# A change to a kernel

A Trainium2 kernel in raw Bass. Each change is traced through the code before it is run; then its result is given, and at the end why.

## The inputs

From the reference program:

~~~python
kernel_name = 'mk_seq_preln_d4_jaxref_r8_15c01c'
~~~

The reference program's inputs, by name, type and shape:

~~~text
L0_attn_x: float32 [8, 512, 128]
L0_attn_norm_w: float32 [128]
L0_attn_in_proj_w: float32 [512, 128]
L0_attn_out_proj_w: float32 [128, 256]
L0_attn_conv_w_f: float32 [256, 1, 4]
L0_attn_conv_b_f: float32 [256]
L0_attn_xproj_w_f: float32 [40, 256]
L0_attn_dtproj_w_f: float32 [256, 8]
L0_attn_dtproj_b_f: float32 [256]
L0_attn_A_log_f: float32 [256, 16]
L0_attn_D_f: float32 [256]
L0_attn_conv_w_b: float32 [256, 1, 4]
L0_attn_conv_b_b: float32 [256]
L0_attn_xproj_w_b: float32 [40, 256]
L0_attn_dtproj_w_b: float32 [256, 8]
L0_attn_dtproj_b_b: float32 [256]
L0_attn_A_log_b: float32 [256, 16]
L0_attn_D_b: float32 [256]
L0_ffn_gate_w: float32 [16, 128]
L0_ffn_gate_b: float32 [16]
L0_ffn_We1: float32 [16, 128, 64]
L0_ffn_be1: float32 [16, 64]
L0_ffn_We2: float32 [16, 64, 128]
L0_ffn_be2: float32 [16, 128]
L0_ffn_We3: float32 [16, 128, 64]
L0_ffn_be3: float32 [16, 64]
L0_ffn_ws1: float32 [128, 128]
L0_ffn_bs1: float32 [128]
L0_ffn_ws2: float32 [128, 128]
L0_ffn_bs2: float32 [128]
L0_ffn_ws3: float32 [128, 128]
L0_ffn_bs3: float32 [128]
L1_attn_Wq: float32 [128, 1024]
L1_attn_Wk: float32 [128, 1024]
L1_attn_Wv: float32 [128, 1024]
L1_attn_Wo: float32 [1024, 128]
L1_attn_rel_bias_table: float32 [32, 16]
L1_ffn_W: float32 [128, 128]
L1_ffn_b: float32 [128]
L1_ffn_R: float32 [8, 128]
L1_ffn_A: float32 [8, 16, 128]
L1_ffn_B: float32 [8, 128, 16]
L2_attn_W_qkv: float32 [384, 128]
L2_attn_W_o: float32 [128, 128]
L2_ffn_Wq: float32 [128, 128]
L2_ffn_bq: float32 [128]
L2_ffn_Wk: float32 [128, 128]
L2_ffn_bk: float32 [128]
L2_ffn_Wv: float32 [128, 128]
L2_ffn_bv: float32 [128]
L2_ffn_Wo: float32 [128, 128]
L2_ffn_bo: float32 [128]
L2_ffn_Wg: float32 [128, 8]
L2_ffn_bg: float32 [8]
L2_ffn_W1: float32 [8, 128, 512]
L2_ffn_b1: float32 [8, 512]
L2_ffn_W2: float32 [8, 512, 128]
L2_ffn_b2: float32 [8, 128]
L2_ffn_g1: float32 [128]
L2_ffn_be1: float32 [128]
L2_ffn_g2: float32 [128]
L2_ffn_be2: float32 [128]
L3_attn_W_qkv: float32 [384, 128]
L3_attn_W_o: float32 [128, 128]
L3_attn_W_LTM: float32 [16, 8, 8]
L3_attn_V_gs: float32 [16]
L3_attn_V_T0: float32 [16]
L3_attn_beta_tau: float32 [16]
L3_attn_beta_gm: float32 [16]
L3_attn_C_ch: float32 [16]
L3_attn_gamma: float32 [16]
L3_attn_alpha_ppd: float32 [1]
L3_attn_IC_threshold: float32 [1]
L3_ffn_Wg: float32 [8, 128]
L3_ffn_W1: float32 [8, 256, 128]
L3_ffn_b1: float32 [8, 256]
L3_ffn_A1: float32 [8, 16, 128]
L3_ffn_B1: float32 [8, 256, 16]
L3_ffn_W2: float32 [8, 128, 256]
L3_ffn_b2: float32 [8, 128]
L3_ffn_A2: float32 [8, 16, 256]
L3_ffn_B2: float32 [8, 128, 16]
L3_ffn_W3: float32 [8, 256, 128]
L3_ffn_b3: float32 [8, 256]
L3_ffn_A3: float32 [8, 16, 128]
L3_ffn_B3: float32 [8, 256, 16]
~~~

## The kernel

This version passes the check below. Parts that the changes do not touch are left out, as marked.

~~~python
from contextlib import ExitStack
import numpy as np
import concourse.bass as bass
from concourse import mybir
ALU = mybir.AluOpType
ACT = mybir.ActivationFunctionType
F32 = mybir.dt.float32
BF16 = mybir.dt.bfloat16
AX = mybir.AxisListType
P = 128
D = 128
SEQ = 512
NJ = SEQ // P
# ... lines 14 to 17 left out
NS = 16
# ... lines 19 to 21 left out
H = 16
DK = 64
TW = SEQ + P * (NJ - 1)
HD = 8
# ... lines 26 to 31 stand in the diff
E3, HID = 8, 256
NG = H * HD * HD // P
class Chain:
    def __init__(self, eng, sem):
        self.eng, self.sem, self.n = eng, sem, 0
    def __call__(self, ins):
        self.n += 1
        ins.then_inc(self.sem, 1)
        self.eng.wait_ge(self.sem, self.n)
def bass_mk_seq(nc, x, cols_f, cols_b, wf, wb, lora, lora_cols, onehot, table, out):
    top = ExitStack()
    def sbt(c, name, shape, dt=F32):
        return c.enter_context(nc.sbuf_tensor(name, shape, dt))
    WF = sbt(top, "WF", [P, wf.shape[1]])
    WB = sbt(top, "WB", [P, wb.shape[1]], BF16)
    def W(name, p=P):
        o, n = cols_f[name]
        return WF[0:p, o:o + n]
    def WBF(name, p=P):
        o, n = cols_b[name]
        return WB[0:p, o:o + n]
    X = sbt(top, "X", [P, NJ, D])
    XN = sbt(top, "XN", [P, NJ, D])
    XT = sbt(top, "XT", [P, SEQ])
# ... lines 56 to 62 stand in the diff
    tiles = "p (j d) -> p j d"
    class Stage:
        def __init__(self, name):
            self.name, self.ctx, self.sems = name, ExitStack(), {}
        def __enter__(self):
            return self
        def sb(self, name, shape, dt=F32, scope=None):
            return sbt(scope or self.ctx, f"{self.name}_{name}", shape, dt)
        def sem(self, name):
# ... lines 72 to 78 stand in the diff
                def _(sp):
                    for s in sems:
                        sp.sem_clear(s)
            self.ctx.close()
    def bc(ap, shape):
        return ap.to_broadcast(shape)
    def norm_tiles(st, tag, src, dst, dst_t, rms=False, gain_t=None, gain=None, shift=None, extra=None,
                   transposed=True):
        ch, normed = st.sem(f"{tag}_chain"), st.sem(f"{tag}_normed")
        turned, evac = st.sem(f"{tag}_turned"), st.sem(f"{tag}_evac")
        shifted, rooted = st.sem(f"{tag}_shifted"), st.sem(f"{tag}_rooted")
        sq = XT if rms else None
        with nc.Block() as block:
            @block.gpsimd
            def _(pool):
                pool.wait_ge(shifted, 1)
                nc.gpsimd.tensor_tensor(rstd[:, :], rstd[:, :], W("minus_half")[:, 0:NJ], ALU.pow).then_inc(rooted, 1)
            @block.vector
            def _(dve):
# ... lines 98 to 113 left out
                for j in range(NJ):
                    if rms:
                        ins = nc.vector.tensor_scalar(dst[:, j, :], src[:, j, :], rstd[:, j:j + 1], None, ALU.mult)
                    else:
                        ins = nc.vector.tensor_scalar(dst[:, j, :], src[:, j, :], mv[:, j, 0:1], rstd[:, j:j + 1],
                                                      ALU.subtract, ALU.mult)
                    if gain is not None:
                        link(ins)
                        link(nc.vector.tensor_tensor(dst[:, j, :], dst[:, j, :], gain, ALU.mult))
                        ins = nc.vector.tensor_tensor(dst[:, j, :], dst[:, j, :], shift, ALU.add)
                    ins.then_inc(normed, 1)
# ... lines 125 to 127 left out
            if transposed:
                @block.tensor
                def _(pe):
                    for j in range(NJ):
                        pe.wait_ge(normed, j + 1)
                        nc.tensor.transpose(PS[7][:, j * P:(j + 1) * P], dst[:, j, :], ident).then_inc(turned, 1)
                @block.scalar
                def _(act):
                    act.wait_ge(turned, NJ)
                    if gain_t is not None:
                        nc.scalar.activation(dst_t[:, :], PS[7][:, :], ACT.Copy, scale=gain_t).then_inc(evac, 1)
                    else:
                        nc.scalar.copy(dst_t[:, :], PS[7][:, :]).then_inc(evac, 1)
    def top2_mask(link, s, mask, E, big1, big2, rank):
        n = NJ * E * E
        a = big1[:, 0:n].rearrange("p (j g o) -> p j g o", j=NJ, g=E)
# ... lines 144 to 150 stand in the diff
        link(nc.vector.tensor_tensor(a, a, b, ALU.add))
        link(nc.vector.tensor_reduce(rank, a, AX.X, ALU.add))
        link(nc.vector.tensor_scalar(mask, rank, 2.0, None, ALU.is_lt))
    def gates(st, src_t, w_gate, E, comb, comb_t, bias=None, grouped_bias=None, eps=None):
        lg, ex, mask = st.sb("lg", [P, NJ, E]), st.sb("ex", [P, NJ, E]), st.sb("mask", [P, NJ, E])
        m1, t4 = st.sb("m1", [P, NJ]), st.sb("t4", [P, 6, NJ, 4])
        big1, big2 = st.sb("cmp1", [P, NJ * E * E]), st.sb("cmp2", [P, NJ * E * E])
        rank = st.sb("rank", [P, NJ, E])
        ch, logits, shifted = st.sem("gchain"), st.sem("logits"), st.sem("shifted")
        exped, combed, turned, evac = st.sem("exped"), st.sem("combed"), st.sem("gturned"), st.sem("gevac")
        with nc.Block() as block:
            @block.tensor
            def _(pe):
                for j in range(NJ):
                    last = nc.tensor.matmul(PS[0][:, j * E:(j + 1) * E], src_t[:, j * P:(j + 1) * P], w_gate,
                                            start=True, stop=True)
                last.then_inc(logits, 1)
                pe.wait_ge(combed, 1)
                for j in range(NJ):
                    last = nc.tensor.transpose(PS[1][0:E, j * P:(j + 1) * P], comb[:, j, :], ident)
                last.then_inc(turned, 1)
            @block.scalar
            def _(act):
                act.wait_ge(shifted, 1)
                nc.scalar.activation(ex[:, :, :], lg[:, :, :], ACT.Exp).then_inc(exped, 1)
                act.wait_ge(turned, 1)
                nc.scalar.copy(comb_t[0:E, :], PS[1][0:E, :]).then_inc(evac, 1)
            @block.vector
            def _(dve):
# ... lines 180 to 194 left out
                if grouped_bias is not None:
# ... lines 196 to 210 left out
                    score = lg
                top2_mask(link, score[:, :, :], mask[:, :, :], E, big1, big2, rank[:, :, :])
                if eps is None:
                    V.tensor_tensor(comb[:, :, :], ex[:, :, :], mask[:, :, :], ALU.mult).then_inc(combed, 1)
                else:
                    link(V.tensor_tensor(ex[:, :, :], ex[:, :, :], mask[:, :, :], ALU.mult))
                    link(V.tensor_reduce(m1[:, :], ex[:, :, :], AX.X, ALU.add))
                    if eps:
                        link(V.tensor_scalar(m1[:, :], m1[:, :], eps, None, ALU.add))
                    link(V.reciprocal(m1[:, :], m1[:, :]))
                    V.tensor_tensor(comb[:, :, :], ex[:, :, :], bc(m1[:, :].unsqueeze(2), [P, NJ, E]),
                                    ALU.mult).then_inc(combed, 1)
    def attention(st, scores, vals, dv, O, causal=False, bias_of=None, evac_act=lambda u: u % 2,
# ... lines 224 to 234 stand in the diff
        n_act = [0]
        n_dve = [0]
        for u in range(U):
            n_act.append(n_act[-1] + bool(evac_act(u)))
            n_dve.append(n_dve[-1] + (not evac_act(u)))
        def keys(u):
            return P * (u % NJ + 1) if causal else SEQ
# ... lines 242 to 248 left out
        with nc.Block() as block:
# ... lines 250 to 286 left out
            def _(dve):
                link = Chain(dve, ch)
                for s in range(U + 5):
                    if s < U:
# ... lines 291 to 297 left out
                        else:
                            nc.vector.tensor_reduce(nmax[:, s:s + 1], PS[s % NS_][:, 0:keys(s)], AX.X, ALU.max,
                                                    negate=True).then_inc(maxed, 1)
# ... lines 301 to 304 left out
                    if u >= 0 and u % NJ == NJ - 1:
                        h = u // NJ
                        dve.wait_ge(weighed, u + 1)
                        r = rden[:, h % 2, :]
                        link(nc.vector.reciprocal(r, out_ps(h)[:, :, dv]))
                        nc.vector.tensor_tensor(O[:, :, h * dv:(h + 1) * dv], out_ps(h)[:, :, 0:dv],
                                                bc(r.unsqueeze(2), [P, NJ, dv]), ALU.mult).then_inc(normed, 1)
            @block.scalar
            def _(act):
                for s in range(U + 3):
                    if act_ahead is not None and s < U:
                        act_ahead(act, s)
                    if s < U:
                        act.wait_ge(maxed, s + 1)
                        if s >= NP_:
                            act.wait_ge(turned, s - NP_ + 1)
                        src = biased[:, s % NS_, :] if bias_of else PS[s % NS_][:, 0:keys(s)]
                        nc.scalar.activation(prob[:, s % NP_, 0:keys(s)], src, ACT.Exp, bias=nmax[:, s:s + 1],
                                             scale=-1.0 if bias_of else 1.0).then_inc(exped, 1)
# ... lines 324 to 329 stand in the diff
        ach, line, lined, stored = st.sem("ach"), st.sem("line"), st.sem("lined"), st.sem("stored")
        LO = st.sb("LO", [R1, lora.shape[1]])
        OH = st.sb("OH", [32, 1024])
        TB = st.sb("TB", [32, H])
        LN = st.sb("LN", [H, 1024])
        def lo(name):
# ... lines 336 to 364 left out
            def _(pe):
                pe.wait_ge(ld_x, 48)
                for i in range(2):
                    nc.tensor.matmul(PS[6 + i][0:H, :], TB[:, :], OH[:, i * 512:(i + 1) * 512],
                                     start=True, stop=True).then_inc(line, 1)
                for i, (a, b, w) in enumerate(jobs()):
                    if i >= 4:
                        pe.wait_ge(folded, i - 3)
                    nc.tensor.matmul(PS[i % 4][:, 0:w.shape[1]], a, b, start=True, stop=True).then_inc(fold, 1)
# ... lines 374 to 387 left out
            def _(act):
                act.wait_ge(ld, 128)
                nc.scalar.activation(W("A"), W("A"), ACT.Exp).then_inc(ach, 1)
        T = {n: st.sb(f"m_{n}", [P, NG]) for n in ("v", "a", "e", "l", "sp", "g", "t", "c", "u")}
# ... lines 392 to 397 left out
                def link(ins):
                    ins.then_inc(dv, 1)
                    n[0] += 1
                    dve.wait_ge(dv, n[0])
# ... lines 402 to 437 left out
    with nc.Fori(0, x.shape[0]) as b:
        with Stage("mamba") as st:
            got = st.sem("got")
            with nc.Block() as block:
                @block.sync
                def _(sp):
                    sp.dma_start(X[:, :, :], one(xs, b)).then_inc(got, 16)
                    sp.wait_ge(got, 16)
# ... lines 446 to 463 left out
                def _(pe):
                    for e in range(2 * ND):
                        nc.tensor.matmul(PS[e][:, :], W("in_T")[:, e * P:(e + 1) * P], XT[:, :],
                                         start=True, stop=True).then_inc(pr, 1)
# ... lines 468 to 480 left out
                def _(pool):
                    nc.gpsimd.memset(xi[:, :, :, 0:PAD], 0.0).then_inc(zr, 1)
                    nc.gpsimd.memset(dts[:, :, :], 1.0).then_inc(zr, 1)
                    for t in range(ND):
                        pool.wait_ge(xid, t + 1)
                        nc.gpsimd.tensor_copy(xi[:, 1, t, PAD:], xi[:, 0, t, SEQ + PAD - 1:PAD - 1:-1]).then_inc(rch, 1)
# ... lines 487 to 567 left out
                def _(pool):
                    for i in range(2 * ND):
                        pool.wait_ge(dd, i + 1)
                        nc.gpsimd.tensor_tensor(du[:, i // ND, i % ND, :], delta[:, i // ND, i % ND, :],
                                                xc[:, i // ND, i % ND, :], ALU.mult).then_inc(dud, 1)
# ... lines 573 to 580 left out
            bcast, c_cp, dec, drv = st.sem("bcast"), st.sem("c_cp"), st.sem("dec"), st.sem("drv")
            scn, rd, acc, yev = st.sem("scn"), st.sem("rd"), st.sem("acc"), st.sem("yev")
            ych, outp = st.sem("ych"), st.sem("outp")
            with nc.Block() as block:
                @block.tensor
                def _(pe):
                    def spread(m):
                        d, n = m // NS, m % NS
# ... lines 589 to 597 stand in the diff
                        if m + 1 < 2 * NS:
                            spread(m + 1)
                        d, n = m // NS, m % NS
                        for t in range(ND):
                            u = m * ND + t
                            pe.wait_ge(rd, u + 1)
                            nc.tensor.matmul(PS[4 + 2 * d + t][:, :], ident, read[:, u % R, :],
                                             start=(n == 0), stop=(n == NS - 1)).then_inc(acc, 1)
# ... lines 606 to 612 left out
                def _(act):
                    for m in range(2 * NS):
# ... lines 615 to 618 left out
                        nc.scalar.copy(c_all[:, m % 2, :], PS[2 + m % 2][:, :]).then_inc(c_cp, 1)
# ... lines 620 to 627 left out
                def _(dve):
# ... lines 629 to 648 left out
                    for t in range(ND):
                        V.scalar_tensor_tensor(ysum[:, t, :], xc[:, 0, t, :], W("D")[:, t:t + 1], PS[4 + t][:, :],
                                               ALU.mult, ALU.add)
                        link(V.scalar_tensor_tensor(xc[:, 1, t, :], xc[:, 1, t, :], W("D")[:, ND + t:ND + t + 1],
                                                    PS[6 + t][:, :], ALU.mult, ALU.add))
                        link(V.tensor_tensor(ysum[:, t, :], ysum[:, t, :], xc[:, 1, t, ::-1], ALU.add))
                        ins = V.scalar_tensor_tensor(ysum[:, t, :], ysum[:, t, :], 0.5, zs[:, t, :], ALU.mult, ALU.mult)
                    ins.then_inc(yev, 1)
# ... lines 657 to 659 left out
                def _(pool):
                    for u in range(UN):
                        m = u // ND
                        pool.wait_ge(scn, u + 1)
                        pool.wait_ge(c_cp, m + 1)
                        if u >= R:
                            pool.wait_ge(acc, u - R + 1)
                        nc.gpsimd.tensor_tensor(read[:, u % R, :], state[:, u % R, :], c_all[:, m % 2, :],
                                                ALU.mult).then_inc(rd, 1)
        with Stage("moe0") as st:
            norm_tiles(st, "ln", X, XN, XT)
# ... lines 671 to 676 stand in the diff
            with nc.Block() as block:
                @block.tensor
                def _(pe):
# ... lines 680 to 686 left out
                    for r in range(NP0):
                        if r >= 2:
                            pe.wait_ge(gated, r - 1)
                        k = 3 * (r % 2)
                        nc.tensor.matmul(PS[k][:, :], W("We1")[:, r * P:(r + 1) * P], XT[:, :], start=True, stop=True)
# ... lines 692 to 698 stand in the diff
                            down(r - 1)
                    down(NP0 - 1)
                    for j in range(NJ):
                        last = nc.tensor.matmul(PS[6][:, j * D:(j + 1) * D], comb_t[:, j * P:(j + 1) * P],
                                                W("be2", E0), start=False, stop=(j == NJ - 1), skip_group_check=True)
                    last.then_inc(used, 1)
                @block.scalar
                def _(act):
                    for r in range(NP0):
                        act.wait_ge(hid, r + 1)
                        if r >= 2:
                            act.wait_ge(gated, r - 1)
                        nc.scalar.activation(s1[:, r % 2, :], PS[3 * (r % 2)][:, :], ACT.Silu,
                                             bias=W("be1")[:, r:r + 1]).then_inc(act1, 1)
                @block.vector
                def _(dve):
                    link = Chain(dve, ch)
                    V = nc.vector
                    for r in range(NP0):
# ... lines 718 to 721 left out
                        ins = V.scalar_tensor_tensor(g[:, r % 2, :], PS[k + 1][:, :], W("be3")[:, r:r + 1],
                                                     s1[:, r % 2, :], ALU.add, ALU.mult)
                        if r < NP0 - 1:
                            link(ins)
                            ins = V.tensor_tensor(g[:, r % 2, :], g[:, r % 2, :], PS[k + 2][:, :], ALU.mult)
# ... lines 727 to 732 left out
            vals = st.sb("vals", [P, NJ, H, DK + 1])
            O = st.sb("O", [P, NJ, H * DK])
            qk = st.sb("qk", [P, 2, 2, SEQ])
# ... lines 736 to 739 left out
                def _(pe):
                    for i in range(2 * NJ):
                        j, c = i // 2, i % 2
                        if i >= 4:
                            pe.wait_ge(vc, i - 3)
                        nc.tensor.matmul(PS[i % 4][:, :], XT[:, j * P:(j + 1) * P], W("Wv")[:, c * 512:(c + 1) * 512],
                                         start=True, stop=True).then_inc(vp, 1)
                @block.gpsimd
                def _(pool):
                    nc.gpsimd.memset(vals[:, :, :, DK], 1.0)
                @block.scalar
                def _(act):
                    for i in range(2 * NJ):
                        j, c = i // 2, i % 2
                        act.wait_ge(vp, i + 1)
                        nc.scalar.copy(vals[:, j, c * 8:(c + 1) * 8, 0:DK],
                                       PS[i % 4][:, :].rearrange("p (h v) -> p h v", v=DK)).then_inc(vc, 1)
# ... lines 757 to 760 left out
                def _(sp):
                    for h in range(H):
                        if h >= 2:
                            sp.wait_ge(st.sems["maxed"], NJ * (h - 1))
                        line = bias_dram[h:h + 1, :]
                        src = bass.AP(line.tensor, line.offset, [[1, P], [1, TW]])
                        sp.dma_start(toep[:, h % 2, :], src).then_inc(toep_ld[h % 2], 16)
# ... lines 768 to 799 left out
            ot = st.sb("ot", [P, 2, SEQ])
# ... lines 801 to 822 left out
                def _(act):
                    for c in range(NC1):
                        act.wait_ge(tn, c + 1)
                        if c >= 2:
                            act.wait_ge(dn, c - 1)
                        nc.scalar.copy(ot[:, c % 2, :].rearrange("p (j t) -> p j t", j=NJ)[:, :, ::-1],
                                       PS[c % 2][:, :].rearrange("p (j t) -> p j t", j=NJ)).then_inc(ev, 1)
                @block.vector
                def _(dve):
                    dve.wait_ge(dn, NC1)
                    nc.vector.tensor_tensor(X[:, :, :], X[:, :, :], PS[4][:, :].rearrange(tiles, j=NJ), ALU.add)
        with Stage("lora1") as st:
            norm_tiles(st, "ln", X, XN, XT)
            comb, comb_t = st.sb("comb", [P, NJ, E1]), st.sb("comb_t", [E1, SEQ])
# ... lines 837 to 839 left out
            with nc.Block() as block:
# ... lines 841 to 858 left out
                def _(dve):
# ... lines 860 to 867 left out
                    link(nc.vector.tensor_tensor(X[:, :, :], X[:, :, :], bc(W("b_1").unsqueeze(1), [P, NJ, D]), ALU.add))
                    dve.wait_ge(dn, 1)
                    nc.vector.tensor_tensor(X[:, :, :], X[:, :, :], PS[2][:, :].rearrange(tiles, j=NJ), ALU.add)
                @block.scalar
                def _(act):
# ... lines 873 to 898 stand in the diff
                        view = parts[i][:, :, :].rearrange("p (j r) s -> p j (r s)", j=NJ)
# ... lines 900 to 906 stand in the diff
                            last.then_inc(tn, 1)
                            n += 1
                @block.scalar
                def _(act):
                    for j in range(NJ if bias is None else 0):
                        act.wait_ge(pj, j + 1)
                        nc.scalar.copy(qkv[:, j, :], PS[j][:, 0:2 * D]).then_inc(qcp, 1)
                        nc.scalar.copy(vals[:, j, :, 0:HD],
                                       PS[j][:, 2 * D:3 * D].rearrange("p (h v) -> p h v", v=HD)).then_inc(vcp, 1)
                    n = 0
                    for i in range(2):
                        for r in range(H // 2):
                            act.wait_ge(tn, n + 1)
                            nc.scalar.copy(turned[i][:, r, :], PS[4 + n % 4][:, 0:SEQ // 2].bitcast(BF16)).then_inc(ev, 1)
                            n += 1
                @block.vector
                def _(dve):
                    V = nc.vector
                    link = Chain(dve, ch)
                    if bias is None:
                        dve.wait_ge(qcp, NJ)
# ... lines 928 to 942 left out
                    shape = [P, NJ, 2 * H, HD // 2]
# ... lines 944 to 954 left out
                    for i, slots in enumerate((((0, 1, 2), (3, 4), (5,)), ((0, 3, 5), (1, 4), (2,)))):
                        left = rot[:, :, i * D:(i + 1) * D]
                        flat = left.rearrange("p j (h f) -> p j h f", f=HD)
                        part = parts[i][:, :, :].rearrange("p (j h) s -> p j h s", j=NJ)
                        for lvl, where in enumerate(slots):
                            first = part[:, :, :, where[0] * HD:(where[0] + 1) * HD]
                            if lvl == 2:
                                V.tensor_copy(first, flat).then_inc(ready, 1)
                                continue
                            link(V.tensor_copy(first, flat))
# ... lines 965 to 980 stand in the diff
            with nc.Block() as block:
                @block.tensor
                def _(pe):
                    for j in range(NJ):
                        last = nc.tensor.transpose(PS[0][:, j * P:(j + 1) * P], O[:, j, :], ident)
                    last.then_inc(tn, 1)
                    pe.wait_ge(ev, 1)
                    for j in range(NJ):
                        last = nc.tensor.matmul(PS[1][:, j * P:(j + 1) * P], ot[:, j * P:(j + 1) * P], w_o,
                                                start=True, stop=True)
                    last.then_inc(dn, 1)
                @block.scalar
                def _(act):
                    act.wait_ge(tn, 1)
                    nc.scalar.copy(ot[:, :], PS[0][:, :]).then_inc(ev, 1)
                @block.vector
                def _(dve):
                    link = Chain(dve, ch)
                    if bias is not None:
                        link(nc.vector.tensor_tensor(add_to[:, :, :], add_to[:, :, :], bc(bias.unsqueeze(1), [P, NJ, D]), ALU.add))
                    dve.wait_ge(dn, 1)
                    nc.vector.tensor_tensor(add_to[:, :, :], add_to[:, :, :], PS[1][:, :].rearrange(tiles, j=NJ), ALU.add)
        with Stage("attn2") as st:
            norm_tiles(st, "ln", X, XN, XT)
            O = st.sb("O", [P, NJ, D])
# ... lines 1006 to 1079 left out
                O = st.sb("O", [P, NJ, D])
# ... lines 1081 to 1083 left out
            comb, comb_t = st0.sb("comb", [P, NJ, E2]), st0.sb("comb_t", [E2, SEQ])
# ... lines 1085 to 1089 left out
        with Stage("memory") as st:
            norm_tiles(st, "ln", X, XN, XT)
            qkv = st.sb("qkv", [P, NJ, 3 * D])
# ... lines 1093 to 1095 left out
            qkv_t = st.sb("qkv_t", [P, 3, SEQ])
            pj, cp, ch, kn, tn, ev, vsh, vrt = (st.sem(n) for n in ("pj", "cp", "ch", "kn", "tn", "ev", "vsh", "vrt"))
            with nc.Block() as block:
                @block.gpsimd
                def _(pool):
                    pool.wait_ge(vsh, 1)
                    nc.gpsimd.tensor_tensor(var[:, :], var[:, :], W("minus_half"), ALU.pow).then_inc(vrt, 1)
# ... lines 1103 to 1116 left out
                def _(act):
                    for j in range(NJ):
                        act.wait_ge(pj, j + 1)
                        nc.scalar.copy(qkv[:, j, :], PS[j][:, 0:3 * D]).then_inc(cp, 1)
                    for n, i in enumerate((0, 2, 1)):
                        act.wait_ge(tn, n + 1)
                        nc.scalar.copy(qkv_t[:, i, :], PS[4 + n][:, :]).then_inc(ev, 1)
                @block.vector
                def _(dve):
# ... lines 1126 to 1130 left out
                    shape = [P, NJ, H, HD]
# ... lines 1132 to 1138 left out
                    V.tensor_scalar(var[:, :], var[:, :], 1.0 / HD, EPS, ALU.mult, ALU.add).then_inc(vsh, 1)
                    dve.wait_ge(vrt, 1)
                    V.tensor_tensor(k, k, bc(var_v.unsqueeze(3), shape), ALU.mult).then_inc(kn, 1)
# ... lines 1142 to 1144 left out
            red = st.sb("red", [P, 2, SEQ])
            yt = st.sb("yt", [P, SEQ])
            reps, vd, hd, sd, gd, summed, yev, dn = (st.sem(n) for n in ("reps", "vd", "hd", "sd", "gd", "summed", "yev", "dn"))
            with nc.Block() as block:
                @block.tensor
# ... lines 1150 to 1164 stand in the diff
                    total(NG - 1)
                    pe.wait_ge(yev, 1)
                    for j in range(NJ):
# ... lines 1168 to 1170 left out
                def _(act):
# ... lines 1172 to 1177 left out
                    act.wait_ge(summed, NG)
                    nc.scalar.copy(yt[:, :], PS[6][:, :]).then_inc(yev, 1)
                @block.vector
                def _(dve):
                    V = nc.vector
                    for g in range(NG):
# ... lines 1184 to 1187 left out
                        V.tensor_tensor_scan(mem[:, g % 2, :], bc(W("ret")[:, g:g + 1], [P, SEQ]), heb[:, g % 2, :], 0.0,
                                             ALU.mult, ALU.add).then_inc(sd, 1)
                        dve.wait_ge(sd, g + 1)
# ... lines 1191 to 1196 left out
        with Stage("moe3") as st:
            norm_tiles(st, "ln", X, XN, XT)
            comb, comb_t = st.sb("comb", [P, NJ, E3]), st.sb("comb_t", [E3, SEQ])
# ... lines 1200 to 1202 left out
            written = st.sem("written")
            with nc.Block() as block:
                @block.sync
                def _(sp):
                    sp.dma_start(one(ys, b), X[:, :, :]).then_inc(written, 16)
                    sp.wait_ge(written, 16)
# ... lines 1209 to 1237 stand in the diff
    nb = 16
    out = (rel > 0).astype(np.int32) * nb
    rp = np.abs(rel)
    large = 8 + (np.log(np.maximum(rp, 1).astype(np.float32) / np.float32(8)) / np.float32(np.log(128 / 8)) * np.float32(8)).astype(np.int32)
    out = out + np.where(rp < 8, rp, np.minimum(large, nb - 1))
    return (np.arange(32)[:, None] == out[None]).astype(np.float32)
def kernel(**inputs):
# ... lines 1245 to 1250 left out
    def pack(items, index, rows, dtype=np.float32):
        at, parts = 0, []
        for name, a in items:
            a = np.asarray(a)
            a = a.reshape(a.shape[0], -1)
            full = np.zeros((rows, a.shape[1]), dtype)
# ... lines 1257 to 1261 left out
    def rows(v):
# ... lines 1263 to 1318 left out
~~~

## The check

Each version is built for the chip and then run in the instruction-level simulator with its race detector on. The run must end, and the outputs must be finite and agree with the reference within bounds. A version can fail by a data race, a semaphore race, a deadlock, NaN or inf, wrong values, a read of memory that it has not written, or a refusal by the build. The simulator fills memory that was never written with NaN and refuses most reads of bytes that still belong to an earlier tile.

## Change 1, to the kernel above

~~~diff
--- before.py
+++ after.py
@@ -26,6 +26,9 @@
 HS = 64
 SPLITS = 6
 SK = SPLITS * HD
+SM = SK + 3
+VW = 32
+GH = 4
 E0, INTER = 16, 64
 E1, R1 = 8, 16
 E2, FF = 8, 512
@@ -56,7 +59,8 @@
     stats = sbt(top, "stats", [P, NJ, 6])
     mv = sbt(top, "mv", [P, NJ, 2])
     rstd = sbt(top, "rstd", [P, NJ])
-    PS = [top.enter_context(nc.psum_tensor(f"PS{i}", [P, 512], F32)) for i in range(8)]
+    BANKS = top.enter_context(nc.psum_tensor("BANKS", [P, 8, 512], F32))
+    PS = [BANKS[:, i, :] for i in range(8)]
     ident = W("ident")
     ident_b = WBF("ident_b")
     bias_dram = nc.dram_tensor("bias_line", [H, 1024], F32, kind="Internal").ap()
@@ -72,7 +76,9 @@
             s = self.ctx.enter_context(nc.semaphore(f"{self.name}_{name}"))
             self.sems[name] = s
             return s
-        def __exit__(self, *_):
+        def __exit__(self, failed, *_):
+            if failed:
+                return
             sems = list(self.sems.values())
             with nc.Block() as block:
                 @block.sync
@@ -144,7 +150,7 @@
         b = big2[:, 0:n].rearrange("p (j g o) -> p j g o", j=NJ, g=E)
         other = bc(s.unsqueeze(2), [P, NJ, E, E])
         own = bc(s.unsqueeze(3), [P, NJ, E, E])
-        tri = W(f"tri{E}").rearrange("p (g o) -> p g o", g=E)
+        tri = WBF(f"tri{E}").rearrange("p (g o) -> p g o", g=E)
         nc.vector.tensor_tensor(a, other, own, ALU.is_gt)
         link(nc.vector.tensor_tensor(b, other, own, ALU.is_equal))
         link(nc.vector.tensor_tensor(b, b, bc(tri.unsqueeze(1), [P, NJ, E, E]), ALU.mult))
@@ -224,11 +230,12 @@
                   loads=None, pe_ahead=None, act_ahead=None):
         U = H * NJ
         NS_, NP_, NT_ = 3, 3, 2
-        prob = st.sb("prob", [P, NP_, SEQ])
-        probt = st.sb("probt", [P, NT_, SEQ])
-        biased = st.sb("biased", [P, NS_, SEQ]) if bias_of else None
-        nmax = st.sb("nmax", [P, U])
-        rden = st.sb("rden", [P, 2, NJ])
+        short = ExitStack()
+        prob = st.sb("prob", [P, NP_, SEQ], scope=short)
+        probt = st.sb("probt", [P, NT_, SEQ], scope=short)
+        biased = st.sb("biased", [P, NS_, SEQ], scope=short) if bias_of else None
+        nmax = st.sb("nmax", [P, U], scope=short)
+        rden = st.sb("rden", [P, 2, NJ], scope=short)
         scored, maxed, exped = st.sem("scored"), st.sem("maxed"), st.sem("exped_p")
         turned, evac_d, evac_a = st.sem("turned_p"), st.sem("evac_d"), st.sem("evac_a")
         weighed, normed, ch = st.sem("weighed"), st.sem("head_normed"), st.sem("achain")
@@ -324,6 +331,157 @@
                     u = s - 2
                     if 0 <= u < U and evac_act(u):
                         evac(act, nc.scalar.copy, evac_a, u)
+        short.close()
+    def head8_attention(st, parts_q, turned, vals, causal, O):
+        NGR = H // GH
+        PER = 2 * NJ
+        LAG = PER + 2
+        RING = 3
+        PR = 4
+        held = ExitStack()
+        qm = st.sb("qm", [P, 2, 2, SEQ], BF16, scope=held)
+        prob = st.sb("prob", [P, PR, 2, SEQ], scope=held)
+        nmax = st.sb("nmax", [P, NJ, H], scope=held)
+        ot = st.sb("o_t", [P, 2, SEQ], scope=held)
+        rden = st.sb("rden", [P, NJ, GH], scope=held)
+        s_done, t_done, maxed, exped, split = (st.sem(n) for n in ("s_done", "t_done", "maxed", "exped8", "split"))
+        q_turned, q_moved, weighed, o_moved, o_turned, o_normed, ch = (
+            st.sem(n) for n in ("q_turned", "q_moved", "weighed", "o_moved", "o_turned", "o_normed", "chain8"))
+        N = NGR * PER
+        order = []
+        for s in range(N + LAG):
+            order += [("S", s)] * (s < N) + [("T", s - LAG)] * (0 <= s - LAG)
+        slot = {item: n % RING for n, item in enumerate(order)}
+        def bank_free(pe, item):
+            n = order.index(item)
+            if n >= RING:
+                kind, i = order[n - RING]
+                pe.wait_ge(maxed if kind == "S" else exped, i + 1)
+        def span(kind, i):
+            tile = i % PER // 2
+            if not causal:
+                return 0, SEQ
+            return (0, P * (tile + 1)) if kind == "S" else (P * tile, SEQ)
+        def banks(kind, i):
+            lo, hi = span(kind, i)
+            k = 2 * slot[kind, i]
+            return BANKS[:, k:k + 2, lo:hi]
+        with nc.Block() as block:
+            @block.tensor
+            def _(pe):
+                def score(kind, i, rows, left, right, later, sem):
+                    bank_free(pe, (kind, i))
+                    tile = i % PER // 2
+                    lo, hi = span(kind, i)
+                    out = banks(kind, i)
+                    for h in range(2):
+                        a = left[HS * h:HS * h + rows, P * tile:P * (tile + 1)]
+                        last = nc.tensor.matmul(out[:, h, :], a, right[HS * h:HS * h + rows, lo:hi],
+                                                start=True, stop=not causal)
+                    if causal:
+                        for h in range(2):
+                            o = P * tile - lo
+                            last = nc.tensor.matmul(out[:, h, o:o + P], ident_b, later, start=False, stop=True)
+                    last.then_inc(sem, 1)
+                for s in range(N + LAG + 6):
+                    if s < N:
+                        r = 2 * (s // PER) + s % 2
+                        score("S", s, SK, turned[0][:, r, :], turned[1][:, r, :], WBF("later"), s_done)
+                    if s % PER == 1 and 1 <= s // PER <= NGR:
+                        g = s // PER - 1
+                        pe.wait_ge(split, g + 1)
+                        if g == 1:
+                            pe.wait_ge(q_moved, 1)
+                        if g >= 2:
+                            pe.wait_ge(o_normed, g - 1)
+                        view = parts_q[:, :, :].rearrange("p (j r) s -> p j (r s)", j=NJ)
+                        bank = PS[7].bitcast(BF16)
+                        for pair in range(2):
+                            for j in range(NJ):
+                                last = nc.tensor.transpose(bank[:, (pair * NJ + j) * P:(pair * NJ + j + 1) * P],
+                                                           view[:, j, (2 * g + pair) * P:(2 * g + pair + 1) * P], ident_b)
+                        last.then_inc(q_turned, 1)
+                    i = s - LAG
+                    if 0 <= i < N:
+                        g = i // PER
+                        if i % PER == 0:
+                            pe.wait_ge(q_moved, g + 1)
+                        r = 2 * g + i % 2
+                        score("T", i, SM, turned[1][:, r, :], qm[:, g % 2, i % 2, :], WBF("later_T"), t_done)
+                    i = s - LAG - 2
+                    if 0 <= i < N and i % 2:
+                        g, kt = i // PER, i % PER // 2
+                        pe.wait_ge(exped, i + 1)
+                        if kt == 0 and g:
+                            pe.wait_ge(o_moved, g)
+                        lo = P * kt if causal else 0
+                        for h in range(GH):
+                            last = nc.tensor.matmul(PS[6][VW * h:VW * (h + 1), lo:], vals[:, kt, GH * g + h, :],
+                                                    prob[:, (i - 1 + h // 2) % PR, h % 2, lo:],
+                                                    start=(kt == 0), stop=(kt == NJ - 1))
+                        last.then_inc(weighed, 1)
+                    i = s - LAG - 4
+                    if 0 <= i < N and i % PER == PER - 1:
+                        g = i // PER
+                        pe.wait_ge(o_moved, g + 1)
+                        pe.wait_ge(q_moved, min(g + 2, NGR))
+                        if g == NGR - 1:
+                            pe.wait_ge(o_normed, g)
+                        for j in range(NJ):
+                            last = nc.tensor.transpose(PS[7][:, j * P:(j + 1) * P], ot[:, g % 2, j * P:(j + 1) * P], ident)
+                        last.then_inc(o_turned, 1)
+            @block.scalar
+            def _(act):
+                for s in range(N + LAG + 6):
+                    if s % PER == 1 and 1 <= s // PER <= NGR:
+                        g = s // PER - 1
+                        act.wait_ge(q_turned, g + 1)
+                        nc.scalar.copy(qm[:, g % 2, :, :].rearrange("p a t -> p (a t)"), PS[7].bitcast(BF16)).then_inc(q_moved, 1)
+                    i = s - LAG - 3
+                    if 0 <= i < N and i % PER == PER - 1:
+                        g = i // PER
+                        act.wait_ge(weighed, NJ * (g + 1))
+                        if g >= 2:
+                            act.wait_ge(o_turned, g - 1)
+                        nc.scalar.copy(ot[:, g % 2, :], PS[6]).then_inc(o_moved, 1)
+                    i = s - LAG
+                    if 0 <= i < N:
+                        act.wait_ge(t_done, i + 1)
+                        if i >= PR:
+                            act.wait_ge(weighed, (i - PR) // 2 + 1)
+                        lo, hi = span("T", i)
+                        nc.scalar.activation(prob[:, i % PR, :, lo:hi], banks("T", i), ACT.Exp).then_inc(exped, 1)
+            @block.vector
+            def _(dve):
+                V = nc.vector
+                link = Chain(dve, ch)
+                part = parts_q[:, :, :].rearrange("p (j h) s -> p j h s", j=NJ)
+                for s in range(N + LAG + 7):
+                    if s < N:
+                        g, j = s // PER, s % PER // 2
+                        h = GH * g + 2 * (s % 2)
+                        dve.wait_ge(s_done, s + 1)
+                        V.tensor_reduce(nmax[:, j, h:h + 2], banks("S", s), AX.X, ALU.max, negate=True).then_inc(maxed, 1)
+                        if s % PER == PER - 1:
+                            dve.wait_ge(maxed, s + 1)
+                            m = nmax[:, :, GH * g:GH * (g + 1)]
+                            for lvl in range(3):
+                                p = part[:, :, GH * g:GH * (g + 1), SK + lvl]
+                                ins = V.tensor_copy(p, m)
+                                if lvl < 2:
+                                    link(ins)
+                                    link(V.tensor_tensor(m, m, p, ALU.subtract))
+                            ins.then_inc(split, 1)
+                    i = s - LAG - 5
+                    if 0 <= i < N and i % PER == PER - 1:
+                        g = i // PER
+                        dve.wait_ge(o_turned, g + 1)
+                        got = PS[7].rearrange("p (j h v) -> p j h v", j=NJ, v=VW)
+                        link(V.reciprocal(rden[:, :, :], got[:, :, :, HD]))
+                        out = O[:, :, GH * g * HD:GH * (g + 1) * HD].rearrange("p j (h v) -> p j h v", v=HD)
+                        V.tensor_tensor(out, got[:, :, :, 0:HD], bc(rden[:, :, :].unsqueeze(3), [P, NJ, GH, HD]),
+                                        ALU.mult).then_inc(o_normed, 1)
+        held.close()
     with Stage("init") as st:
         ld, ld_b, ld_x, ch = st.sem("ld"), st.sem("ld_b"), st.sem("ld_x"), st.sem("ch")
         fold, folded = st.sem("fold"), st.sem("folded")
@@ -589,9 +747,9 @@
                         if m >= 2:
                             pe.wait_ge(drv, ND * (m - 1))
                             pe.wait_ge(c_cp, m - 1)
-                        nc.tensor.matmul(PS[m % 2][:, :], WBF("sel_bc", 96)[:, n * P:(n + 1) * P],
+                        nc.tensor.matmul(PS[m % 2][:, :], bc(WBF("pick", 96)[:, n:n + 1], [96, P]),
                                          bcs[:, d, :], start=True, stop=True)
-                        nc.tensor.matmul(PS[2 + m % 2][:, :], WBF("sel_bc", 96)[:, (NS + n) * P:(NS + n + 1) * P],
+                        nc.tensor.matmul(PS[2 + m % 2][:, :], bc(WBF("pick", 96)[:, NS + n:NS + n + 1], [96, P]),
                                          bcs[:, d, :], start=True, stop=True).then_inc(bcast, 1)
                     spread(0)
                     for m in range(2 * NS):
@@ -671,6 +829,35 @@
             comb, comb_t = st.sb("comb", [P, NJ, E0]), st.sb("comb_t", [E0, SEQ])
             gates(st, XT, W("gate_T"), E0, comb, comb_t, grouped_bias=W("gate_b"))
             NP0 = E0 * INTER // P + 1
+            cp3, cp3_t, left = st.sb("cp3", [P, NJ, 96], BF16), st.sb("cp3_t", [96, SEQ], BF16), st.sb("left", [P, NJ, E0])
+            pz, pch, pd, pt, pe_ = (st.sem(n) for n in ("pz", "pch", "pd", "pt", "pe"))
+            with nc.Block() as block:
+                @block.gpsimd
+                def _(pool):
+                    nc.gpsimd.memset(cp3[:, :, :], 0.0).then_inc(pz, 1)
+                @block.vector
+                def _(dve):
+                    link = Chain(dve, pch)
+                    dve.wait_ge(pz, 1)
+                    src = comb[:, :, :]
+                    for lvl in range(3):
+                        part = cp3[:, :, 32 * lvl:32 * lvl + E0]
+                        ins = nc.vector.tensor_copy(part, src)
+                        if lvl < 2:
+                            link(ins)
+                            link(nc.vector.tensor_tensor(left[:, :, :], src, part, ALU.subtract))
+                            src = left[:, :, :]
+                    ins.then_inc(pd, 1)
+                @block.tensor
+                def _(pe):
+                    pe.wait_ge(pd, 1)
+                    for j in range(NJ):
+                        last = nc.tensor.transpose(PS[7].bitcast(BF16)[0:96, j * P:(j + 1) * P], cp3[:, j, :], ident_b)
+                    last.then_inc(pt, 1)
+                @block.scalar
+                def _(act):
+                    act.wait_ge(pt, 1)
+                    nc.scalar.copy(cp3_t[:, :], PS[7].bitcast(BF16)[0:96, 0:SEQ]).then_inc(pe_, 1)
             s1 = st.sb("s1", [P, 2, SEQ])
             g = st.sb("g", [P, 2, SEQ])
             hid, act1, gated, used, ch = st.sem("hid"), st.sem("act1"), st.sem("gated"), st.sem("used"), st.sem("ch")
@@ -692,7 +879,8 @@
                         last = nc.tensor.matmul(PS[k + 1][:, :], W("We3")[:, r * P:(r + 1) * P], XT[:, :],
                                                 start=True, stop=True)
                         if r < NP0 - 1:
-                            last = nc.tensor.matmul(PS[k + 2][:, :], W("sel_e0", E0)[:, r * P:(r + 1) * P], comb_t[:, :],
+                            two = bc(WBF("pick", 96)[:, 2 * r:2 * r + 2].unsqueeze(2), [96, 2, INTER])
+                            last = nc.tensor.matmul(PS[k + 2][:, :], two, cp3_t[:, :],
                                                     start=True, stop=True)
                         last.then_inc(hid, 1)
                         if r:
@@ -873,26 +1061,30 @@
                     act.wait_ge(tn, 1)
                     nc.scalar.copy(gh_t[:, :], PS[1][:, :]).then_inc(ev, 1)
         def rope_attention(st, w_qkv, bias, half, causal, O):
-            qkv = st.sb("qkv", [P, NJ, 2 * D])
-            rot = st.sb("rot", [P, NJ, 2 * D])
-            vals = st.sb("vals", [P, NJ, H, HD + 1])
-            tmp = st.sb("tmp", [P, 2, NJ, D])
-            parts = [st.sb(f"parts_{n}", [P, NJ * H, HS], BF16) for n in "qk"]
-            turned = [st.sb(f"parts_{n}T", [P, H // 2, SEQ], BF16) for n in "qk"]
-            pj, one_, vcp, qcp, ch = (st.sem(n) for n in ("pj", "one", "vcp", "qcp", "rchain"))
+            held = ExitStack()
+            vals = st.sb("vals", [P, NJ, H, VW], scope=held)
+            parts = [st.sb(f"parts_{n}", [P, NJ * H, HS], BF16, scope=held) for n in "qk"]
+            turned = [st.sb(f"parts_{n}T", [P, H // 2, SEQ], BF16, scope=held) for n in "qk"]
+            short = ExitStack()
+            qkv = st.sb("qkv", [P, NJ, 2 * D], scope=short)
+            rot = st.sb("rot", [P, NJ, 2 * D], scope=short)
+            tmp = st.sb("tmp", [P, 2, NJ, D], scope=short)
+            pj, vcp, qcp, ch = (st.sem(n) for n in ("pj", "vcp", "qcp", "rchain"))
             ready, tn, ev, zero = (st.sem(n) for n in ("ready", "ttn", "tev", "zero"))
             with nc.Block() as block:
                 @block.gpsimd
                 def _(pool):
+                    nc.gpsimd.memset(vals[:, :, :, HD + 1:], 0.0)
                     nc.gpsimd.memset(vals[:, :, :, HD], 1.0)
-                    for i in range(2):
-                        nc.gpsimd.memset(parts[i][:, :, SK:], 0.0).then_inc(zero, 1)
+                    nc.gpsimd.memset(parts[0][:, :, SK:], 0.0).then_inc(zero, 1)
+                    nc.gpsimd.memset(parts[1][:, :, SK:SM], 1.0).then_inc(zero, 1)
+                    nc.gpsimd.memset(parts[1][:, :, SM:], 0.0).then_inc(zero, 1)
                 @block.tensor
                 def _(pe):
                     for j in range(NJ):
                         nc.tensor.matmul(PS[j][:, 0:3 * D], XT[:, j * P:(j + 1) * P], w_qkv,
                                          start=True, stop=True).then_inc(pj, 1)
-                    pe.wait_ge(zero, 2)
+                    pe.wait_ge(zero, 3)
                     n = 0
                     for i in range(2):
                         pe.wait_ge(ready, i + 1)
@@ -900,7 +1092,7 @@
                         for r in range(H // 2):
                             if n >= 4:
                                 pe.wait_ge(ev, n - 3)
-                            bank = PS[4 + n % 4][:, :].bitcast(BF16)
+                            bank = PS[4 + n % 4].bitcast(BF16)
                             for j in range(NJ):
                                 last = nc.tensor.transpose(bank[:, j * P:(j + 1) * P],
                                                            view[:, j, r * P:(r + 1) * P], ident_b)
@@ -965,16 +1157,9 @@
                             for w in where[1:]:
                                 V.tensor_copy(part[:, :, :, w * HD:(w + 1) * HD], first)
                             link(V.tensor_tensor(flat, flat, first, ALU.subtract))
-            def scores(pe, u, ps):
-                h, j = u // NJ, u % NJ
-                o = HS * (h % 2)
-                q = turned[0][o:o + SK, h // 2, j * P:(j + 1) * P]
-                k = turned[1][o:o + SK, h // 2, 0:ps.shape[1]]
-                if not causal:
-                    return nc.tensor.matmul(ps, q, k, start=True, stop=True)
-                nc.tensor.matmul(ps, q, k, start=True, stop=False)
-                return nc.tensor.matmul(ps[:, j * P:(j + 1) * P], ident_b, WBF("later"), start=False, stop=True)
-            attention(st, scores, vals, HD, O, causal=causal)
+            short.close()
+            head8_attention(st, parts[0], turned, vals, causal, O)
+            held.close()
         def project_back(st, tag, O, w_o, add_to, bias=None):
             tn, ev, dn, ch = (st.sem(f"{tag}_{n}") for n in ("tn", "ev", "dn", "ch"))
             ot = st.sb(f"{tag}_ot", [P, SEQ])
@@ -1150,15 +1335,18 @@
                 def _(pe):
                     def total(g):
                         pe.wait_ge(gd, g + 1)
-                        nc.tensor.matmul(PS[6][:, :], W("sel_sum")[:, g * P:(g + 1) * P], red[:, g % 2, :],
+                        nc.tensor.matmul(PS[6][:, :], W("sum_e")[:, P - 2 * HD * (g + 1):2 * P - 2 * HD * (g + 1)], red[:, g % 2, :],
                                          start=(g == 0), stop=(g == NG - 1)).then_inc(summed, 1)
                     for g in range(NG):
                         if g >= 2:
                             pe.wait_ge(gd, g - 1)
                         k = 3 * (g % 2)
-                        nc.tensor.matmul(PS[k][:, :], W("sel_d")[:, g * P:(g + 1) * P], qkv_t[:, 2, :], start=True, stop=True)
-                        nc.tensor.matmul(PS[k + 1][:, :], W("sel_e")[:, g * P:(g + 1) * P], qkv_t[:, 1, :], start=True, stop=True)
-                        nc.tensor.matmul(PS[k + 2][:, :], W("sel_e")[:, g * P:(g + 1) * P], qkv_t[:, 0, :],
+                        own = ident[:, g * 2 * HD:(g + 1) * 2 * HD]
+                        by_d = bc(own.unsqueeze(2), [P, 2 * HD, HD])
+                        by_e = bc(own.rearrange("p (h e) -> p h e", h=2).unsqueeze(2), [P, 2, HD, HD])
+                        nc.tensor.matmul(PS[k][:, :], by_d, qkv_t[:, 2, :], start=True, stop=True)
+                        nc.tensor.matmul(PS[k + 1][:, :], by_e, qkv_t[:, 1, :], start=True, stop=True)
+                        nc.tensor.matmul(PS[k + 2][:, :], by_e, qkv_t[:, 0, :],
                                          start=True, stop=True).then_inc(reps, 1)
                         if g:
                             total(g - 1)
@@ -1209,29 +1397,18 @@
     top.close()
 def constants():
     c = {"ident": np.eye(P), "minus_half": np.full((P, NJ * H), -0.5)}
+    tri = {}
     for E in (4, E1, E0):
-        c[f"tri{E}"] = np.broadcast_to(np.tril(np.ones((E, E)), -1).ravel(), (P, E * E))
-    sel = np.zeros((E0, E0 * INTER))
-    for e in range(E0):
-        sel[e, e * INTER:(e + 1) * INTER] = 1
-    c["sel_e0"] = sel
+        tri[f"tri{E}"] = np.broadcast_to(np.tril(np.ones((E, E)), -1).ravel(), (P, E * E))
     inv = (1.0 / (np.float32(10000.0) ** (np.arange(0, HD, 2, dtype=np.float32) / np.float32(HD)))).astype(np.float32)
     ang = (np.arange(SEQ, dtype=np.float32)[:, None] * inv[None]).astype(np.float32)
     for n, f in (("cos", np.cos), ("sin", np.sin)):
         c[n] = f(ang.astype(np.float64)).reshape(NJ, P, HD // 2).transpose(1, 0, 2).reshape(P, -1)
-    ch = np.arange(H * HD * HD)
-    h, d, e = ch // 64, ch // 8 % 8, ch % 8
-    sd, se = np.zeros((P, ch.size)), np.zeros((P, ch.size))
-    sd[h * 8 + d, ch] = 1
-    se[h * 8 + e, ch] = 1
-    c["sel_d"], c["sel_e"] = sd, se
-    c["sel_sum"] = sd.T.reshape(NG, P, P).transpose(1, 0, 2).reshape(P, -1)
-    b = {"ident_b": np.eye(P), "later": np.triu(np.full((P, P), -1e30), 1)}
-    s = np.zeros((96, 2 * NS, P))
-    for n in range(2 * NS):
-        for part in range(3):
-            s[32 * part + n, n] = 1
-    b["sel_bc"] = s.reshape(96, -1)
+    pairs = P // HD
+    c["sum_e"] = np.pad(np.repeat(np.eye(pairs), HD, axis=0), ((0, 0), (P - pairs, P - pairs)))
+    b = {**tri, "ident_b": np.eye(P), "later": np.triu(np.full((P, P), -1e30), 1),
+         "later_T": np.tril(np.full((P, P), -1e30), -1)}
+    b["pick"] = np.tile(np.eye(2 * NS), (3, 1))
     return c, b
 def relative_buckets():
     rel = np.arange(1024) - (SEQ - 1)
~~~

### Trace

1. The diff, hunk by hunk.
- Constants: `SM = 51`, `VW = 32`, `GH = 4`.
- PSUM: one `BANKS` tensor [128, 8, 512]; `PS[i]` becomes a view of it.
- `__exit__`: returns early on an exception.
- `top2_mask`: `tri` comes from the bf16 pack.
- `attention`: five buffers go into `short`, closed after the block.
- `head8_attention`: new, with `qm`, `prob`, `nmax`, `o_t`, `rden`, fourteen semaphores, banks 0-5 as three pairs, PS[6], PS[7].
- mamba `spread`: broadcast columns of `pick`.
- moe0: new block making `cp3`, `cp3_t`; the selector becomes `two`.
- `rope_attention`: scopes, wider `vals`, ones in `parts[1]`, `zero` reaches 3, call to `head8_attention`.
- memory: broadcast views of `ident`, sliding `sum_e`.
- `constants`: old selectors removed, `tri*`, `later_T`, `pick`, `sum_e` added.

2. PSUM view. 8 x 512 fp32 is 16 KiB per partition, the whole memory, and each `PS[i]` is exactly one 2 KiB bank. `PS[7].bitcast(BF16)` is 1024 elements. Most printed users still slice with two indices.

3. `tri` and the other constants. E is 4, 8 or 16, and `E1`, `E2`, `E3` are 8, so every printed name exists. A bf16 0/1 against an fp32 tensor is a legal two-input VectorE operation. `pick` is `np.tile(np.eye(32), (3, 1))`, 96 x 32; column n has ones at rows n, 32+n and 64+n, as the removed `sel_bc` had. Broadcast to [96, 128] gives the same stationary values. Uses of removed names in left-out lines cannot be checked.

4. Memory selectors. For group g, `by_d` column c is ident column 16g + c//8, which equals the old `sel_d`. `by_e` has order (h, d, e) and picks 16g + 8h + e, which equals `sel_e`. `sum_e` is 112 + 16 + 112 = 240 columns; g=0 slices 112:240, g=7 slices 0:128, and the nonzero block lands at output columns 16g..16g+15. Values agree. Would a stationary operand with step 0 and three free dims be refused? The operand form is one start with step/count pairs up to four dims, and [P,2,8,8] fits it. The Trainium skill does not say more about a zero step there.

5. moe0 block. GpSimd clears `cp3`, and VectorE waits `pz`. Copy, subtract, copy, subtract each go through `link`; the last copy raises `pd` to 1. TensorE transposes four [128, 96] bf16 tiles into PS[7] columns 0:512, `pt` goes to 1, and ScalarE copies all 96 rows. Columns not holding gates are zero from the memset, so nothing unwritten is read. `two` for r picks experts 2r and 2r+1, 64 columns each: 128 outputs. Three bf16 parts restore the gates closely.

6. Rope preparation. `parts[0]` gets zeros in 48:64; `parts[1]` ones in 48:51 and zeros in 51:64. VectorE writes 0:48, which is disjoint. TensorE waits `zero` at 3, all the increments there are. `vals` gets 9:32 zero, 8 one, 0:8 from ScalarE (from VectorE when there is a bias), all before the block ends. `short` closes after that block, and the new buffers come after, so lifetimes nest.

7. Ring of bank pairs. N=32, LAG=10. `order` is S0..S9, then S10,T0,S11,T1,...,S31,T21, then T22..T31. S13 has n=16 and waits on order[13]=T1, exped>=2; T3 has n=17 and waits on S12, maxed>=13; T22 has n=54 and waits on T20. Each wait names the pair's former reader, so no bank is written while being read.

8. First group. VectorE reduces S0..S7, waits its own `maxed` at 8, then writes the three bf16 parts of -max with links, and `split` reaches 1. At s=9 TensorE transposes eight 128-column blocks into PS[7]; ScalarE copies to `qm[:, 0]`. At s=10 T0 waits `q_moved` 1. Rows 48:51 of `qm` multiply the ones in `turned[1]`, so T holds score minus max. `later_T` masks key > query on the diagonal. For a causal T, lo = P*tile and o = 0; for S, o = P*tile. Both stay inside the span.

9. Could group 1's maxima be written while group 0 is transposed? VectorE writes them after s_done 16, issued after the s=9 transposes, and TensorE matmuls complete in program order. Different heads as well.

10. Weighing. At s=13, i=1 waits exped>=2 and uses prob slots 0 and 1 for heads 0..3. ScalarE's i=4 waits weighed>=1, i=6 waits 2, so a slot is reused only after its read. The four outputs start at partitions 0, 32, 64, 96, one quadrant each, so a `start` clears only its own head's bits in PS[6], as the Trainium skill's PSUM page describes the zero region; its TensorE page names those four starts as legal. kt=0 covers all 512 queries, and when causal later kt narrow to lo=128*kt, matching the written part of `prob`. All 128 rows get data since `vals` is 32 wide.

11. PS[7] sequence: q0 (s=9), q1 (17), o0 (21), q2 (25), o1 (29), q3 (33), o2 (37), o3 (45). q1 waits `q_moved` 1; o0 waits `q_moved` 2; q2 waits `o_normed` 1; o1 waits `q_moved` 3; q3 waits `o_normed` 2; o2 waits `q_moved` 4; o3 waits `o_normed` 3. Every overwrite follows its reader.

12. PS[6] and `ot`. The copy for g=0 (ScalarE s=20) waits weighed 4, raised at TensorE s=19; group 1's kt=0 (s=21) waits `o_moved` 1. `ot` slot 0 is rewritten for g=2 after `o_turned` 1. `rden` for g=1 follows `o_turned` 2, which lies behind q2's wait on `o_normed` 1. No bare reuse remains.

13. Is there a cycle? VectorE at s=22 reduces S22, then waits `o_turned` 1, issued at TensorE s=21, whose needs are S20's maximum and `o_moved` 1. ScalarE at s=36 needs weighed 12 from TensorE s=35. At s=45 TensorE needs `o_moved` 4 from ScalarE s=44; loop bounds 48 and 49 include o3 and its normalisation at s=46. No engine waits for a later step of its partner.

14. `qm` slot 0 is rewritten at s=25 after `q_turned` 3, which follows T7 on TensorE's in-order matmuls. `got` as (j, 4 heads, 32) puts the denominator at column 8, the ones of `vals`; VectorE takes one PSUM input. Space falls: removed selectors free about 24 KiB per partition, while the main new buffer, `prob`, is 16 KiB and scoped.

15. Weighing it. No ordering, value or lifetime fault was found. The riskiest new access is the shared PS[7], closed by `pe.wait_ge(q_moved, min(g + 2, NGR))` and the `o_normed` waits. What is left is a builder refusal of the broadcast stationary operands or of the output at partition 96, which no printed line supports. The forecast is a pass.

Verdict before the run: it passes the check (chance of passing: 77 in 100).

### Result

The version was refused by the build.

~~~text
AssertionError: matmul: the stationary operand (lhsT) lowers to [[752, 96], [1, 2], [0, 64]], which must be a [K, M] pattern with exactly one free dimension (got 3 dims including the partition dim); slice or rearrange lhsT so its free dims merge (the compiler back end: "RHS AP can only have one free dimension")
  line 1493, in kernel: bass_mk_seq(nc, d["in_x"], cols, cols_b, d["in_wf"], d["in_wb"], d["in_lora"], lora_cols, d["in_onehot"], d["in_table"], out)
  line 865, in bass_mk_seq: @block.tensor
  line 883, in _: last = nc.tensor.matmul(PS[k + 2][:, :], two, cp3_t[:, :],
~~~

## Trying a fix

The build refuses the moe0 matmul into `PS[k + 2]`. Its stationary operand `two` lowers to `[[752, 96], [1, 2], [0, 64]]`: 96 partitions, two `pick` columns at step 1, each repeated 64 times at step 0. Steps 1 and 0 cannot merge, and this stationary operand must have exactly one free dimension. The line that builds `two` with `unsqueeze(2)` sets this off. Step 4 raised the question for the memory operands and settled it wrongly. There `by_d` has steps 1 and 0 over 16 and 8, and `by_e` has 8, 0 and 1 over 2, 8 and 8, so both would be refused next. The mamba operands repeat one column, a single free dimension. The selectors must be contiguous rows. Building them once, inside their stages, from `pick` and `ident` keeps the smaller packs; splitting `by_d` would need outputs at partitions not divisible by 32.

~~~diff
--- before.py
+++ after.py
@@ -831,4 +831,5 @@
             NP0 = E0 * INTER // P + 1
             cp3, cp3_t, left = st.sb("cp3", [P, NJ, 96], BF16), st.sb("cp3_t", [96, SEQ], BF16), st.sb("left", [P, NJ, E0])
+            sel0 = st.sb("sel0", [96, E0 * INTER], BF16)
             pz, pch, pd, pt, pe_ = (st.sem(n) for n in ("pz", "pch", "pd", "pt", "pe"))
             with nc.Block() as block:
@@ -849,4 +850,6 @@
                             src = left[:, :, :]
                     ins.then_inc(pd, 1)
+                    nc.vector.tensor_copy(sel0[:, :].rearrange("p (e i) -> p e i", e=E0),
+                                          bc(WBF("pick", 96)[:, 0:E0].unsqueeze(2), [96, E0, INTER]))
                 @block.tensor
                 def _(pe):
@@ -880,6 +883,5 @@
                                                 start=True, stop=True)
                         if r < NP0 - 1:
-                            two = bc(WBF("pick", 96)[:, 2 * r:2 * r + 2].unsqueeze(2), [96, 2, INTER])
-                            last = nc.tensor.matmul(PS[k + 2][:, :], two, cp3_t[:, :],
+                            last = nc.tensor.matmul(PS[k + 2][:, :], sel0[:, r * P:(r + 1) * P], cp3_t[:, :],
                                                     start=True, stop=True)
                         last.then_inc(hid, 1)
@@ -1280,4 +1282,5 @@
             var = st.sb("var", [P, NJ * H])
             qkv_t = st.sb("qkv_t", [P, 3, SEQ])
+            sel_d, sel_e = st.sb("sel_d", [P, NG * P]), st.sb("sel_e", [P, NG * P])
             pj, cp, ch, kn, tn, ev, vsh, vrt = (st.sem(n) for n in ("pj", "cp", "ch", "kn", "tn", "ev", "vsh", "vrt"))
             with nc.Block() as block:
@@ -1323,4 +1326,7 @@
                     link(V.tensor_reduce(var_v, s4, AX.X, ALU.add))
                     V.tensor_scalar(var[:, :], var[:, :], 1.0 / HD, EPS, ALU.mult, ALU.add).then_inc(vsh, 1)
+                    V.tensor_copy(sel_d[:, :].rearrange("p (c e) -> p c e", e=HD), bc(ident.unsqueeze(2), [P, P, HD]))
+                    V.tensor_copy(sel_e[:, :].rearrange("p (h d e) -> p h d e", h=H, d=HD),
+                                  bc(ident.rearrange("p (h e) -> p h e", h=H).unsqueeze(2), [P, H, HD, HD]))
                     dve.wait_ge(vrt, 1)
                     V.tensor_tensor(k, k, bc(var_v.unsqueeze(3), shape), ALU.mult).then_inc(kn, 1)
@@ -1342,7 +1348,6 @@
                             pe.wait_ge(gd, g - 1)
                         k = 3 * (g % 2)
-                        own = ident[:, g * 2 * HD:(g + 1) * 2 * HD]
-                        by_d = bc(own.unsqueeze(2), [P, 2 * HD, HD])
-                        by_e = bc(own.rearrange("p (h e) -> p h e", h=2).unsqueeze(2), [P, 2, HD, HD])
+                        by_d = sel_d[:, g * P:(g + 1) * P]
+                        by_e = sel_e[:, g * P:(g + 1) * P]
                         nc.tensor.matmul(PS[k][:, :], by_d, qkv_t[:, 2, :], start=True, stop=True)
                         nc.tensor.matmul(PS[k + 1][:, :], by_e, qkv_t[:, 1, :], start=True, stop=True)
~~~

Each of the three operands becomes a contiguous run of 128 columns with the selector values unchanged, so the stationary rule is met in moe0 and in memory. The copies end in a block before the one whose matmuls read them. New space is 2 KiB per partition in moe0 and 8 KiB in memory, below the roughly 24 KiB of selectors removed. The remaining risk is a fault in `head8_attention`, which the build had not yet reached. Chance of passing: 72 in 100.

The patched version passed the check.

The run bears out all the hunks together, none alone; nothing was run on a chip. That the memory operands would be refused as well follows from the same rule, but the failed build stopped at moe0 and never reached them. The patch cures the fault. "The selectors must be contiguous rows" is too strict: the one-column step-0 operand in `spread` builds. "Building them once" is false too, since the copies repeat on each `nc.Fori` pass. Given up: the direct broadcast views, for 2 KiB and 8 KiB of stage space per partition.

## Why change 1 failed

The deciding rule is the builder's: after merging, a matmul's stationary operand must, without `perf_mode=DoubleRow`, be a [K, M] pattern with exactly one free dimension. Before the change `W("sel_e0", E0)`, `W("sel_d")` and `W("sel_e")` were stored expanded, so every selector was a plain slice of 128 columns and met it. The change moved that expansion into the access pattern.

On a chip. The build refuses this version, so no program exists and nothing reaches a chip.

The trace in hindsight. Step 4 went wrong. It asked the right question, whether a step-0 stationary operand with several free dims would be refused, and closed it with "The operand form is one start with step/count pairs up to four dims, and [P,2,8,8] fits it." That is the general tensor layout; it was assumed to hold for the weights of a matmul. The Trainium skill's TensorE page speaks of a weight load by a single column count and, for fast weight load, one step between columns, which was a warning though not the stated rule.

Step 5 checked `two` only for its values ("128 outputs") and never wrote out its pattern beside the passing kernel's plain slice `W("sel_e0", E0)[:, r * P:(r + 1) * P]`, which would have shown the new shape. Step 3's operand is sound, because one broadcast column is one free dimension.

Step 15 named this refusal as the remaining risk, then dismissed it. The patched version passed with `head8_attention` untouched, so the refusal was the only fault that the check found.

Step 1 also miscounts: `head8_attention` makes twelve semaphores (five and seven), not fourteen. Nothing in the result turned on that. Step 13 lists too few needs for TensorE at s=21: S21 also waits for `exped` 10, and o0 for `q_moved` 2. ScalarE raises them at s=19 and s=17, so no cycle follows.

To carry over. When a change gives a matmul a new view as its stationary operand, broadcast or not, write out its step/count pairs after merging. Without `perf_mode=DoubleRow`, more than one free dimension is refused, while one broadcast column passes.
